# A change to a kernel

A Trainium2 kernel in Tile. Each change is traced through the code before it is run; then its result is given, and at the end why.

## The kernel

This version passes the check below. Parts that the changes do not touch are left out, as marked.

~~~python
from contextlib import ExitStack
import concourse.bass as bass
import concourse.tile as tile
from concourse import mybir
from concourse.masks import make_identity
from concourse._compat import with_exitstack
F32 = mybir.dt.float32
BF = mybir.dt.bfloat16
I32 = mybir.dt.int32
AF = mybir.ActivationFunctionType
ALU = mybir.AluOpType
AX = mybir.AxisListType
PSUM = bass.MemoryType.PSUM
DRAM = bass.MemoryType.DRAM
EPS = 1e-5
def split_edges(n_edges):
    for p in range(128, 0, -1):
        if n_edges % p == 0:
            return p, n_edges // p
@with_exitstack
def general_path(
    ctx: ExitStack,
# ... lines 23 to 34 left out
):
    nc = tc.nc
    P = 128
    N, D = x.shape
    E, A = edge_attr.shape
    L, R = weights.shape[:2]
    NT = (N + P - 1) // P
    NP = NT * P
    K = R * NP
    HI = K // P
    NLAST = N - (NT - 1) * P
    EP, ET = split_edges(E)
    S = P - 1
    T = 4 * ((E // S + 1 + 3) // 4)
    ROWS = T * S + 1
    A1 = A + 1
    W = A + 3
    PAD = float(K + 1)
    DC = D // P
    NB = (R + 1) * DC
    const = ctx.enter_context(tc.tile_pool(name="const", bufs=1))
    dram = ctx.enter_context(tc.tile_pool(name="dram", bufs=1, space=DRAM))
    table = dram.tile([ROWS, W], F32, name="table")
    attr_t = dram.tile([A1, T * P], F32, name="attr_t")
    sums = dram.tile([K, D], F32, name="sums")
    x_mid = [dram.tile([N, D], F32, name=f"x_mid{l}") for l in range(L - 1)]
    def unordered(ins, group, reason):
        tc.declare_no_dep(ins.ins, group=group, reason=reason)
        tc.add_to_no_dep_group(group, ins.ins)
    def after_all(ins, earlier):
        for e in earlier:
            tc.add_manual_dep(ins.ins, e.ins.name, mybir.DependencyInfo(
                mybir.DependencyClass.Sync, mybir.DependencyReason.DATA))
    ident = const.tile([P, P], F32, name="ident")
    make_identity(nc, ident)
    ident_b = const.tile([P, P], BF, name="ident_b")
    nc.vector.tensor_copy(ident_b, ident)
    iota_f = const.tile([P, P], F32, name="iota_f")
    nc.gpsimd.iota(iota_f, pattern=[[1, P]], base=0, channel_multiplier=0,
                   allow_small_or_imprecise_dtypes=True)
    rel = const.tile([P, P], F32, name="rel")
    nc.gpsimd.iota(rel, pattern=[[1, P]], base=0, channel_multiplier=-1,
                   allow_small_or_imprecise_dtypes=True)
    row_f = const.tile([P, 1], F32, name="row_f")
    nc.gpsimd.iota(row_f, pattern=[[1, 1]], base=0, channel_multiplier=1,
                   allow_small_or_imprecise_dtypes=True)
    before = const.tile([P, P], F32, name="before")
    nc.vector.tensor_scalar(before, rel, 0.0, None, op0=ALU.is_gt)
    after = const.tile([P, P], F32, name="after")
    nc.vector.tensor_scalar(after, rel, 0.0, None, op0=ALU.is_lt)
    shift = const.tile([P, P], F32, name="shift")
    nc.vector.tensor_scalar(shift, rel, 1.0, None, op0=ALU.is_equal)
    ones = const.tile([P, P], F32, name="ones")
    nc.vector.memset(ones, 1.0)
    b_sb = const.tile([1, L, D], F32, name="b_sb")
    nc.scalar.dma_start(b_sb, biases[None, :, :])
    ew_sb = const.tile([A1, D], F32, name="ew_sb")
    nc.scalar.dma_start(ew_sb[:A, :], edge_w)
    nc.scalar.dma_start(ew_sb[A:A1, :], edge_b[None, :])
    x0 = const.tile([P, NT, D], F32, name="x0")
# ... lines 95 to 99 left out
    inv = const.tile([P, HI], F32, name="inv")
    src_i = const.tile([P, T], I32, name="src_i")
    seg = const.tile([P, T], F32, name="seg")
    row_i = const.tile([P, T], I32, name="row_i")
    GA = 8
    with tc.tile_pool(name="keys", bufs=1) as keys, tc.tile_pool(name="hot", bufs=3) as hot, \
            tc.tile_pool(name="hist", bufs=1, space=PSUM) as hist_p:
        zero = keys.tile([P, 2048], F32, name="zero")
# ... lines 108 to 114 left out
        pad = keys.tile([P, W], F32, name="pad")
# ... lines 116 to 121 left out
        dst_i = keys.tile([EP, ET], I32, name="dst_i")
        nc.sync.dma_start(dst_i, dst.rearrange("(p t) -> p t", p=EP))
        typ_i = keys.tile([EP, ET], I32, name="typ_i")
        nc.sync.dma_start(typ_i, edge_type.rearrange("(p t) -> p t", p=EP))
        src_e = keys.tile([EP, ET], I32, name="src_e")
        nc.sync.dma_start(src_e, src.rearrange("(p t) -> p t", p=EP))
        lo_i = keys.tile([EP, ET], I32, name="lo_i")
        nc.vector.tensor_scalar(lo_i, dst_i, P - 1, None, op0=ALU.bitwise_and)
        hi_i = keys.tile([EP, ET], I32, name="hi_i")
        nc.vector.tensor_scalar(hi_i, dst_i, 7, None, op0=ALU.arith_shift_right)
        lo = keys.tile([EP, ET], BF, name="lo")
        nc.vector.tensor_copy(lo, lo_i)
        hi = keys.tile([EP, ET], BF, name="hi")
        nc.vector.scalar_tensor_tensor(hi, typ_i, float(NT), hi_i, op0=ALU.mult, op1=ALU.add)
        meta = keys.tile([EP, ET, 3], F32, name="meta")
        nc.vector.memset(meta[:, :, 0], 1.0)
        key = keys.tile([EP, ET], F32, name="key")
        nc.vector.scalar_tensor_tensor(key, typ_i, float(NP), dst_i, op0=ALU.mult, op1=ALU.add)
        nc.vector.tensor_scalar(meta[:, :, 1], key, 1.0, None, op0=ALU.add)
        nc.vector.tensor_copy(meta[:, :, 2], src_e)
        iota_b = keys.tile([P, HI if HI > P else P], BF, name="iota_b")
        nc.gpsimd.iota(iota_b, pattern=[[1, iota_b.shape[1]]], base=0, channel_multiplier=0,
                       allow_small_or_imprecise_dtypes=True)
        before_b = keys.tile([P, P], BF, name="before_b")
        nc.vector.tensor_copy(before_b, before)
        def one_hots(t0, g):
            oh_lo = hot.tile([EP, GA, P], BF, name="oh_lo")
            nc.vector.tensor_tensor(oh_lo[:, :g], iota_b[:EP, None, :P].to_broadcast([EP, g, P]),
                                    lo[:, t0:t0 + g, None].to_broadcast([EP, g, P]), op=ALU.is_equal)
            oh_hi = hot.tile([EP, GA, HI], BF, name="oh_hi")
            nc.vector.tensor_tensor(oh_hi[:, :g], iota_b[:EP, None, :HI].to_broadcast([EP, g, HI]),
                                    hi[:, t0:t0 + g, None].to_broadcast([EP, g, HI]), op=ALU.is_equal)
            return oh_lo, oh_hi
        count_p = hist_p.tile([P, HI], F32, name="count_p")
# ... lines 156 to 161 left out
        count = keys.tile([P, HI], F32, name="count")
        nc.vector.tensor_copy(count, count_p)
        least1 = keys.tile([P, HI], F32, name="least1")
        nc.vector.tensor_scalar(least1, count, 1.0, None, op0=ALU.max)
        nc.vector.reciprocal(inv, least1)
        run_a = keys.tile([P, HI], F32, name="run_a")
        run_b = keys.tile([P, HI], F32, name="run_b")
# ... lines 169 to 175 left out
        first_p = hist_p.tile([P, HI], F32, name="first_p")
        nc.tensor.matmul(first_p, before, count, start=True, stop=False)
        nc.tensor.matmul(first_p, ones, cur, start=False, stop=True)
        first = keys.tile([P, HI], F32, name="first")
        nc.vector.tensor_copy(first, first_p)
        used_p = hist_p.tile([P, HI], F32, name="used_p")
        nc.tensor.matmul(used_p, ident, first, start=True, stop=False, skip_group_check=True)
        place = keys.tile([EP, ET], F32, name="place")
        puts = []
        place_i = keys.tile([EP, ET], I32, name="place_i")
        with tc.tile_pool(name="rank", bufs=3) as rank, \
                tc.tile_pool(name="rank_p", bufs=2, space=PSUM) as rank_p:
            for t0 in range(0, ET, GA):
                g = min(GA, ET - t0)
                rec = rank.tile([EP, GA, W], F32, name="rec", bufs=4)
# ... lines 191 to 194 left out
                for h0 in range(0, g, 4):
                    h = min(4, g - h0)
                    row_p = rank_p.tile([P, 4, P], F32, name="row_p")
# ... lines 198 to 201 left out
                    lo_t = rank.tile([P, 4, P], F32, name="lo_t")
                    nc.vector.tensor_scalar(lo_t[:, :h, :EP], row_p[:, :h, :EP], row_f, None,
                                            op0=ALU.is_equal)
                    same = rank.tile([EP, 4, P], BF, name="same")
# ... lines 206 to 210 left out
                    for i0 in range(0, h, 2):
                        n = min(2, h - i0)
                        at_p = rank_p.tile([EP, 2, HI], F32, name="at_p")
                        for i in range(i0, i0 + n):
                            used = rank.tile([P, HI], F32, name="used", bufs=4)
# ... lines 216 to 223 left out
                        mine = rank.tile([EP, 2, HI], F32, name="mine")
# ... lines 225 to 235 left out
    with tc.tile_pool(name="prep1", bufs=1) as prep1, tc.tile_pool(name="prep", bufs=3) as prep, \
            tc.tile_pool(name="prep_p", bufs=2, space=PSUM) as prep_p:
        key1 = prep1.tile([P, T], F32, name="key1")
        for t0 in range(0, T, GA):
            g = min(GA, T - t0)
            rec = prep.tile([P, GA, W], F32, name="rec_s")
# ... lines 242 to 246 left out
            turned = prep.tile([A1, GA, P], F32, name="turned")
            for h0 in range(0, g, 4):
                h = min(4, g - h0)
                turn_p = prep_p.tile([A1, 4, P], F32, name="turn_p")
# ... lines 251 to 255 left out
        begins = prep1.tile([P, T, 2], F32, name="begins")
        for c0 in range(0, T, 512):
            c1 = min(T, c0 + 512)
            prev_p = prep_p.tile([P, 512], F32, name="prev_p")
# ... lines 260 to 262 left out
            seg_p = prep_p.tile([P, 512], F32, name="prev_p")
# ... lines 264 to 266 left out
        nowhere = prep1.tile([P, 1], F32, name="nowhere")
        nc.vector.tensor_scalar(nowhere, row_f, PAD, None, op0=ALU.add)
        minus = prep1.tile([P, 1], F32, name="minus")
        nc.vector.tensor_scalar(minus, nowhere, 1.0, -1.0, op0=ALU.add, op1=ALU.mult)
        done = prep1.tile([P, 1], F32, name="done")
        nc.vector.tensor_scalar(done, row_f, 0.0, None, op0=ALU.is_gt)
        for c0 in range(0, T, 200):
            c1 = min(T, c0 + 200)
            to_p = prep_p.tile([P, 200, 2], F32, name="to_p")
            for t0 in range(c0, c1, 4):
                h = min(4, c1 - t0)
                oh = prep.tile([P, 4, P], F32, name="oh_seg")
# ... lines 279 to 283 left out
            to = prep.tile([P, 200, 2], F32, name="to")
            nc.vector.tensor_copy(to[:, :c1 - c0], to_p[:, :c1 - c0])
            row_s = prep.tile([P, 200], F32, name="row_s")
# ... lines 287 to 290 left out
    state = ctx.enter_context(tc.tile_pool(name="state", bufs=1))
    x_sb = state.tile([P, NT, D], F32, name="x_sb")
    edge = ctx.enter_context(tc.tile_pool(name="edge", bufs=3))
    wpool = ctx.enter_context(tc.tile_pool(name="wpool", bufs=1))
    node = ctx.enter_context(tc.tile_pool(name="node", bufs=1))
    eps = const.tile([P, 1], F32, name="eps")
    nc.vector.memset(eps, EPS)
    def edge_phase(l, x_rows, readers):
        with tc.tile_pool(name=f"edge_p{l}", bufs=3, space=PSUM) as edge_p:
            last, puts = None, []
            for t0 in range(0, T, 2):
                if t0 % GA == 0:
                    g = min(GA, T - t0)
                    at = edge.tile([A1, GA, P], F32, name="at", bufs=2)
                    nc.sync.dma_start(at[:, :g, :].rearrange("a g p -> a (g p)"),
                                      attr_t[:, t0 * P:(t0 + g) * P])
                xs = edge.tile([P, 2, D], F32, name="xs", bufs=2)
                ew_p = edge_p.tile([P, 2, D], F32, name="ew_p")
# ... lines 309 to 314 left out
                oh = edge.tile([P, 2, P], F32, name="oh")
                nc.vector.tensor_tensor(oh, iota_f[:, None, :].to_broadcast([P, 2, P]),
                                        seg[:, t0:t0 + 2, None].to_broadcast([P, 2, P]), op=ALU.is_equal)
                prod = edge.tile([P, 2, D], F32, name="prod", bufs=2)
                nc.vector.tensor_mul(prod, ew_p, xs)
                msg = edge.tile([P, 2, D], F32, name="msg", bufs=2)
                nc.scalar.activation(msg, prod, AF.Relu)
                sum_p = edge_p.tile([P, 2, D], F32, name="sum_p")
# ... lines 323 to 329 left out
                res = edge.tile([P, 2, D], F32, name="res", bufs=2)
# ... lines 331 to 340 left out
    def load_weights(l):
        w_sb = wpool.tile([P, NB, D], F32, name="w_sb")
        nc.scalar.dma_start(w_sb[:, :R * DC, :], weights[l].rearrange("r (c p) e -> p (r c) e", p=P))
        nc.scalar.dma_start(w_sb[:, R * DC:, :], roots[l].rearrange("(c p) e -> p c e", p=P))
        return w_sb
    def node_phase(l, w_sb, x_in, x_out, puts):
        loads = []
        rows = sums.rearrange("(r c p) d -> c p r d", r=R, p=P)
        with tc.tile_pool(name=f"node_p{l}", bufs=2, space=PSUM) as node_p:
            for c in range(NT):
                n = P if c < NT - 1 else NLAST
                h = node.tile([P, R, D], F32, name="h", bufs=2)
                loads.append(nc.sync.dma_start(h, rows[c]))
                after_all(loads[-1], puts)
                hs = node.tile([P, R, D], F32, name="hs")
                nc.vector.tensor_mul(hs, h, inv[:, c::NT, None].to_broadcast([P, R, D]))
                t_p = node_p.tile([P, NB, P], F32, name="t_p")
                for k in range(NB):
# ... lines 359 to 361 left out
                t_s = node.tile([P, NB, P], F32, name="t_s")
                nc.scalar.activation(t_s[:, :NB // 2], t_p[:, :NB // 2], AF.Copy)
                nc.vector.tensor_copy(t_s[:, NB // 2:], t_p[:, NB // 2:])
                o_p = node_p.tile([P, D], F32, name="o_p")
                for k in range(NB):
                    nc.tensor.matmul(o_p, t_s[:, k, :], w_sb[:, k, :], start=(k == 0), stop=False)
                nc.tensor.matmul(o_p, ones[0:1, :], b_sb[:, l, :], start=False, stop=True)
                nc.vector.scalar_tensor_tensor(x_sb[:, c, :], o_p, 0.0, x_in[:, c, :],
                                               op0=ALU.max, op1=ALU.add)
                if x_out is not None:
                    nc.scalar.dma_start(x_out[c * P:c * P + n, :], x_sb[:n, c, :])
                    continue
                y = node.tile([P, D], F32, name="y")
                nc.vector.tensor_add(y, x_sb[:, c, :], x0[:, c, :])
                stats = node.tile([P, nc.vector.BN_STATS_DIM], F32, name="stats")
                nc.vector.bn_stats(stats, y)
                mv = node.tile([P, nc.vector.BN_AGGR_DIM], F32, name="mv")
                nc.vector.bn_aggr(mv, stats)
                std = node.tile([P, 1], F32, name="std")
                nc.scalar.activation(std, mv[:, 1:2], AF.Sqrt, bias=eps)
                rstd = node.tile([P, 1], F32, name="rstd")
                nc.vector.reciprocal(rstd, std)
                o_s = node.tile([P, D], F32, name="o_s", bufs=2)
                nc.vector.tensor_scalar(o_s, y, mv[:, 0:1], rstd, op0=ALU.subtract, op1=ALU.mult)
                nc.sync.dma_start(out[c * P:c * P + n, :], o_s[:n, :])
        return loads
    readers = zeroed
    for l in range(L):
# ... lines 390 to 393 left out
def ordered_path(ctx, tc, x, attr_laid, A, weights, roots, biases, edge_w, edge_b, out, src, src_i, seg, place_i, consts, x_root,
                 first_rows, node_i):
    nc = tc.nc
    P = 128
    N, D = x.shape
    E = src.shape[0]
    L, R = weights.shape[:2]
    NT = (N + P - 1) // P
    T = (E + P - 1) // P
    T -= T % -2
    U = T // 2
    assert OCT * A == P
    DC = D // P
    WK = R * WIN
    AHEAD = 9
    order, _, moved, least, most = schedule(N, E, 1)
    spans = spans_of(N, E)
    span_of = {u: s for s in spans for u in range(*s)}
    reach = []
    for u, (lo, hi) in enumerate(zip(least, most)):
        if u < order[0]:
            reach.append((ASIDE + lo, ASIDE + hi))
        elif lo // RING == hi // RING:
            reach.append((lo % RING, hi % RING))
        else:
            reach.append((0, RING - 1))
    ident, ones, iota_w = consts
    dram = ctx.enter_context(tc.tile_pool(name="dram_o", bufs=1, space=DRAM))
    x_mid = [dram.tile([N, D], F32, name=f"x_mid{l}") for l in range(L - 1)]
    big = ctx.enter_context(tc.tile_pool(name="big", bufs=1))
    ew_sb = big.tile([P, D], F32, name="ew_sb")
    for j in range(OCT):
        nc.scalar.dma_start(ew_sb[j * A:(j + 1) * A, :], edge_w)
    bias = big.tile([P, 2, D], BF, name="bias")
    with tc.tile_pool(name="bias_s", bufs=1) as bias_s:
        left = bias_s.tile([P, D], F32, name="left")
        nc.scalar.dma_start(left, edge_b[None, :].to_broadcast([P, D]))
        row_i = bias_s.tile([P, 1], I32, name="row_i")
        nc.vector.tensor_copy(row_i, node_i)
        nc.vector.tensor_scalar(row_i, row_i, A - 1, None, op0=ALU.bitwise_and)
        row = bias_s.tile([P, 1], F32, name="row")
        nc.vector.tensor_copy(row, row_i)
        is_row = bias_s.tile([P, PARTS], F32, name="is_row")
        part = bias_s.tile([P, D], BF, name="part")
        rows_of = bias_s.tile([P, D], F32, name="rows_of")
        nc.vector.memset(rows_of, 0.0)
        for k in range(PARTS):
            nc.vector.tensor_scalar(is_row[:, k:k + 1], row, float(k), None, op0=ALU.is_equal)
            nc.vector.tensor_copy(part, left)
            nc.vector.tensor_sub(left, left, part)
            nc.vector.scalar_tensor_tensor(rows_of, part, is_row[:, k:k + 1], rows_of, op0=ALU.mult, op1=ALU.add)
        for i in range(2):
            nc.vector.tensor_copy(bias[:, i, :], rows_of)
    x_all = big.tile([P, NT, D], F32, name="x_all")
    acc = big.tile([P, DC + 1, R, ASIDE + 2 * P + WIN], F32, name="acc")
    inv = big.tile([P, NT, R], F32, name="inv")
    zero = big.tile([P, 1], F32, name="zero_o")
    nc.vector.memset(zero, 0.0)
    eps = big.tile([P, 1], F32, name="eps")
    nc.vector.memset(eps, EPS)
    full_ones = big.tile([P, P], BF, name="full_ones")
    nc.vector.memset(full_ones, 1.0)
    for c in range(DC + 1):
        if c < DC // 2:
            nc.vector.memset(acc[:, c], 0.0)
        else:
            nc.scalar.activation(acc[:, c].rearrange("p r n -> p (r n)"),
                                 zero.to_broadcast([P, R * (ASIDE + 2 * P + WIN)]), AF.Copy)
    nc.vector.memset(x_all[:, NT - 1, :], 0.0)
    for rows_of in x_mid:
        nc.scalar.dma_start(rows_of[:P, :], x_all[:, NT - 1, :])
    came = big.tile([P, 2 * FIRST, P], F32, name="came")
    came_i = came.bitcast(I32)
    edge = ctx.enter_context(tc.tile_pool(name="edge", bufs=2))
    rows = ctx.enter_context(tc.tile_pool(name="rows", bufs=ROWS))
    wpool = ctx.enter_context(tc.tile_pool(name="wpool", bufs=1))
    o_pool = ctx.enter_context(tc.tile_pool(name="o_p", bufs=1, space=PSUM))
    r_pool = ctx.enter_context(tc.tile_pool(name="r_p", bufs=1, space=PSUM))
    at_groups = list(dict.fromkeys(u // GROUP for u in order))
    def first_of(p, n):
        return p == 0 or order[p - 1] // n != order[p] // n
    def last_of(p, n):
        return p == U - 1 or order[p + 1] // n != order[p] // n
    def opens(u):
        p = order.index(u)
        return p == 0 or span_of[order[p - 1]] != span_of[u]
    def closes(u):
        p = order.index(u)
        return p == U - 1 or span_of[order[p + 1]] != span_of[u]
    def load_x(c0):
        n = min(6, NT - 1 - c0)
        if n > 0:
            nc.scalar.dma_start(x_all[:, c0:c0 + n, :], x[c0 * P:(c0 + n) * P, :].rearrange("(c p) d -> p c d", p=P))
        if c0 + 6 >= NT - 1:
            last = N - (NT - 1) * P
            nc.scalar.dma_start(x_all[:last, NT - 1, :], x[N - last:, :])
    def load_root(l):
        r_sb = wpool.tile([P, DC, D], F32, name="r_sb")
        nc.sync.dma_start(r_sb, roots[l].rearrange("(c p) e -> p c e", p=P))
        b_sb = wpool.tile([P, D], F32, name="b_sb")
        nc.sync.dma_start(b_sb, biases[l:l + 1, :].to_broadcast([P, D]))
        return r_sb, b_sb
    def load_at(g):
        at = edge.tile([P, GROUP // OCT, 2, P], F32, name="at", bufs=3)
        nc.sync.dma_start(at.rearrange("p o i e -> p (o i e)"), attr_laid[g])
        return at
    def find_came():
        e = 2 * P * order[0]
        nc.scalar.dma_start(came_i.rearrange("p t e -> p (t e)"),
                            src[e:e + 2 * FIRST * P][None, :].to_broadcast([P, 2 * FIRST * P]))
        for t in range(2 * FIRST):
            nc.vector.tensor_scalar(came[:, t, :], came_i[:, t, :], node_i[:, 0:1], None, op0=ALU.is_equal)
    def layer(l, r_sb, b_sb, ats, early, pools):
        h_pool = pools.enter_context(tc.tile_pool(name="h_p", bufs=2, space=PSUM))
        ew_pool = pools.enter_context(tc.tile_pool(name="ew_p", bufs=OCT, space=PSUM))
        starts = schedule(N, E, LAG)[1]
        moved = schedule(N, E, LAG)[2]
        x_rows = x if l == 0 else x_mid[l - 1]
        w_sb = wpool.tile([P, R * DC, D], F32, name="w_sb")
        CH = DC + 1 if l == 0 else DC
        xs, ew_ps, ohs, h_ps, h_ss, o_ps, rs = {}, {}, {}, {}, {}, {}, {}
        x0s, mvs, oh_bs, t_ss, places = {}, {}, {}, {}, []
        r_next, ats_next, early_next = (None, None), {}, {}
        def gather(u):
            p = order.index(u)
            if p < FIRST:
                xs[u // 2] = early[u // 2]
            else:
                if first_of(p, 2):
                    xs[u // 2] = room(rows, D)
                gather_pair(nc, xs[u // 2], x_rows, src_i, u)
        def pairs_of(q):
            return range(min(2, U - 2 * q))
        def make_ew(o):
            n = min(OCT, U - OCT * o)
            banks = [ew_pool.tile([P, 2, D], F32, name="ew_p") for _ in range(n)]
            for j in range(n):
                ew_ps[OCT * o + j] = banks[j]
                nc.tensor.matmul(banks[j].rearrange("p i d -> p (i d)"), full_ones[j * A:j * A + PARTS, :],
                                 bias[j * A:j * A + PARTS].rearrange("p i d -> p (i d)"), start=True, stop=False)
            for i in range(2):
                for j in range(n):
                    nc.tensor.matmul(banks[j][:, i, :], ats[OCT * o // GROUP][j * A:(j + 1) * A, o % (GROUP // OCT), i, :],
                                     ew_sb[j * A:(j + 1) * A, :], start=False, stop=(i == 1))
        def gather_early(p):
            u = order[p]
            if first_of(p, 2):
                early_next[u // 2] = room(rows, D)
            gather_pair(nc, early_next[u // 2], x_mid[l], src_i, u)
        def complete(q):
            for k in pairs_of(q):
                rest = (r_pool if k else o_pool).tile([P, 2, D], F32, name="r_p" if k else "o_p")
                for i in range(2):
                    nc.tensor.matmul(rest[:, i, :], came[:, 4 * q + 2 * k + i - 2 * order[0], :], x_all[:, 0, :],
                                     start=True, stop=True)
                nc.vector.tensor_add(xs[q][:, k], rest, xs[q][:, k])
        def weigh(q, pairs=None):
            pairs = pairs_of(q) if pairs is None else pairs
            for k in pairs:
                nc.vector.tensor_mul(xs[q][:, k], ew_ps[2 * q + k], xs[q][:, k])
            there = xs[q][:, pairs.start:pairs.stop]
            nc.scalar.activation(there, there, AF.Relu)
        def one_hot(q):
            ohs[q] = edge.tile([P, 4, WK], F32, name="oh", bufs=3)
            n = 2 * len(pairs_of(q))
            for t in range(n):
                nc.vector.tensor_scalar(ohs[q][:, t, :], iota_w, seg[:, 4 * q + t:4 * q + t + 1], None,
                                        op0=ALU.is_equal)
            if l == 0:
                oh_bs[q] = edge.tile([P, 4, WK], BF, name="oh_b", bufs=3)
                nc.scalar.activation(oh_bs[q][:, :n], ohs[q][:, :n], AF.Copy)
        def reduce(u):
            span = span_of[u]
            if opens(u):
                h_ps[span] = h_pool.tile([P, DC + 1, WK], F32, name="h_p")
            if turned(span):
                by_node = h_ps[span].rearrange("p c w -> p (c w)")
                for i in range(2):
                    t = u % 2 * 2 + i
                    nc.tensor.matmul(by_node[:WK, :D], ohs[u // 2][:, t, :], xs[u // 2][:, u % 2, i, :],
                                     start=(i == 0 and opens(u)), stop=(i == 1 and closes(u)), skip_group_check=True)
                    if l == 0:
                        nc.tensor.matmul(by_node[:WK, D:D + 1], oh_bs[u // 2][:, t, :], full_ones[:, 0:1],
                                         start=False, stop=(i == 1 and closes(u)), skip_group_check=True)
                return
            for d in range(CH):
                for i in range(2):
                    nc.tensor.matmul(h_ps[span][:, d, :],
                                     xs[u // 2][:, u % 2, i, d * P:(d + 1) * P] if d < DC else full_ones,
                                     (ohs if d < DC else oh_bs)[u // 2][:, u % 2 * 2 + i, :],
                                     start=(i == 0 and d == 0 and opens(u)), stop=(i == 1 and closes(u)), skip_group_check=True)
        def take(span):
            n = D + 1 if l == 0 else D
            h_ss[span] = edge.tile([P, D + 1], F32, name="h_s", bufs=2)
            nc.scalar.activation(h_ss[span][:WK, :n], h_ps[span].rearrange("p c w -> p (c w)")[:WK, :n], AF.Copy)
        def turn(span):
            for d in range(DC):
                nc.tensor.transpose(h_ps[span][:, d, :], h_ss[span][:WK, d * P:(d + 1) * P], ident[:WK, :WK])
            if l == 0:
                nc.tensor.matmul(h_ps[span][:, DC, :], h_ss[span][:WK, D:D + 1].to_broadcast([WK, P]), ident[:WK, :WK],
                                 start=True, stop=True)
        def add(span):
            u = span[0]
            if places[:1] != [u // 8]:
                u0 = u // 8 * 8
                _, loaded = nc.values_load_multi_w_load_instructions(
                    place_i[0:1, u0:min(u0 + 8, U)], engines=[mybir.EngineType.DVE], min_val=0,
                    max_val=ASIDE + 2 * P - 1, skip_runtime_bounds_check_because="it is a place in acc")
                places[:] = [u // 8, *loaded]
            place = nc.s_assert_within(places[1 + u % 8], *reach[u],
                                       skip_runtime_bounds_check_because="it is a place in acc")
            there = acc[:, :CH, :, bass.ds(place, WIN)]
            nc.vector.tensor_tensor(there, h_ps[span][:, :CH].rearrange("p c (r w) -> p c r w", r=R), there, op=ALU.add)
        def root_turn(c):
            rs[c] = r_pool.tile([P, 2, DC * P], F32, name="r_p")
            for d in range(DC):
                nc.tensor.transpose(rs[c][:, 0, d * P:(d + 1) * P], x_all[:, c, d * P:(d + 1) * P], ident)
        def root_turned(c):
            t_ss[c] = edge.tile([P, DC, P], F32, name="t_s", bufs=1)
            nc.scalar.activation(t_ss[c], rs[c][:, 0, :], AF.Copy)
        def root_mul(c):
            for d in range(DC):
                nc.tensor.matmul(rs[c][:, 1, :], t_ss[c][:, d, :], r_sb[:, d, :], start=(d == 0), stop=(d == DC - 1))
        def root_keep(c):
            nc.vector.tensor_add(x_root[:, at_root[c], :], rs[c][:, 1, :], b_sb)
            if l == L - 1:
                nc.vector.tensor_add(x_all[:, c, :], x_all[:, c, :], x0s[c])
        def node_mul(c, part):
            n = min(P, N - c * P)
            slot = slot_of(c)
            o_p = o_ps[c, part] = (r_pool if part and c < 2 else o_pool).tile(
                [P, 2, D], F32, name="r_p" if part and c < 2 else "o_p")
            for j, r in enumerate(((0,), (1, 2))[part]):
                for d in range(DC):
                    nc.tensor.matmul(o_p[:n, j, :], acc[:, d, r, slot:slot + n], w_sb[:, r * DC + d, :],
                                     start=(d == 0), stop=(d == DC - 1))
            if l == 0 and part == 0:
                for r in range(R):
                    nc.tensor.transpose(o_p[:n, 1, r:r + 1], acc[0:1, DC, r, slot:slot + n], ident[0:1, 0:1])
        def slot_of(c):
            return c % (RING // P) * P if c > 1 else ASIDE + c * P
        def move():
            there = acc[:, :CH, :, ASIDE + P:ASIDE + 2 * P]
            nc.vector.tensor_add(there, there, acc[:, :CH, :, P:2 * P])
        def wrap():
            nc.vector.tensor_add(acc[:, :CH, :, :WIN], acc[:, :CH, :, :WIN], acc[:, :CH, :, RING:ASIDE])
        def clear(slot):
            nc.scalar.activation(acc[:, :CH, :, slot:slot + P],
                                 zero[:, :, None, None].to_broadcast([P, CH, R, P]), AF.Copy)
            if slot == 0:
                nc.scalar.activation(acc[:, :CH, :, RING:ASIDE], zero[:, :, None, None].to_broadcast([P, CH, R, WIN]),
                                     AF.Copy)
        def node_end(c, part):
# ... lines 647 to 652 left out
            for j, r in enumerate(((0,), (1, 2))[part]):
                nc.vector.scalar_tensor_tensor(root, o_p[:n, j, :], inv[:n, c, r:r + 1], root, op0=ALU.mult, op1=ALU.add)
            if part == 0:
                return
            nc.vector.scalar_tensor_tensor(x_all[:n, c, :], root, 0.0, x_all[:n, c, :], op0=ALU.max, op1=ALU.add)
            if l < L - 1:
                nc.sync.dma_start(x_mid[l][c * P:c * P + n, :], x_all[:n, c, :])
                return
            stats = edge.tile([P, nc.vector.BN_STATS_DIM], F32, name="stats")
            nc.vector.bn_stats(stats[:n], x_all[:n, c, :])
            mv = mvs[c] = edge.tile([P, nc.vector.BN_AGGR_DIM + 1], F32, name="mv")
            nc.vector.bn_aggr(mv[:n, :nc.vector.BN_AGGR_DIM], stats[:n])
        def deviate(c):
            n = min(P, N - c * P)
            nc.scalar.activation(mvs[c][:n, 2:3], mvs[c][:n, 1:2], AF.Sqrt, bias=eps[:n])
        def norm(c):
            n = min(P, N - c * P)
            mv = mvs[c]
            nc.vector.reciprocal(mv[:n, 1:2], mv[:n, 2:3])
            nc.vector.tensor_scalar(x_all[:n, c, :], x_all[:n, c, :], mv[:n, 0:1], mv[:n, 1:2],
                                    op0=ALU.subtract, op1=ALU.mult)
            nc.sync.dma_start(out[c * P:c * P + n, :], x_all[:n, c, :])
        def load_x0(c):
            n = min(P, N - c * P)
            x0s[c] = edge.tile([P, D], F32, name="x0", bufs=2)
            if n < P:
                nc.vector.memset(x0s[c], 0.0)
            nc.sync.dma_start(x0s[c][:n, :], x[c * P:c * P + n, :])
        node_at = {s: c for c, s in enumerate(starts)}
        turns_of = [node_at[s] for s in sorted(node_at)]
        at_root = {c: (j + 2 * FIRST) % ROOTS for j, c in enumerate(turns_of)}
        root_at = {}
        for j, c in enumerate(turns_of):
            step = max(3 + int((U - 110) * (1 - (1 - j / NT) ** 0.5)), max(root_at, default=-1) + 4)
            if j >= ROOTS:
                step = max(step, starts[turns_of[j - ROOTS]] + 4)
            assert step + 5 <= starts[c]
            root_at[step] = c
        for it in range(-11, max(starts) + 7):
            def pair(k):
                return order[it + k] if 0 <= it + k < U else None
            if pair(AHEAD) is not None:
                gather(pair(AHEAD))
            if l < L - 1 and 0 <= it + AHEAD - U < FIRST:
                gather_early(it + AHEAD - U)
            if l == 0 and it == 20:
                find_came()
            if pair(AHEAD) is not None and pair(AHEAD) // GROUP not in ats:
                ats[pair(AHEAD) // GROUP] = load_at(pair(AHEAD) // GROUP)
            if l == 0 and it >= -4 and (it + 4) % 20 == 0 and (it + 4) // 20 * 6 < NT - 1:
                load_x((it + 4) // 20 * 6)
            if it == 10:
                nc.sync.dma_start(w_sb, weights[l].rearrange("r (c p) e -> p (r c) e", p=P))
            if l == L - 1 and it + 2 in root_at:
                load_x0(root_at[it + 2])
            if l < L - 1 and it == U - 10:
                r_next = load_root(l + 1)
            if l < L - 1 and U - 10 <= it < U - 8:
                ats_next[at_groups[it - U + 10]] = load_at(at_groups[it - U + 10])
            if pair(0) is not None:
                reduce(pair(0))
            if pair(-1) is not None and closes(pair(-1)) and turned(span_of[pair(-1)]):
                take(span_of[pair(-1)])
            if pair(4) is not None and first_of(it + 4, OCT):
                make_ew(pair(4) // OCT)
            for lag in (LAG + 1, LAG):
                if pair(-lag) is not None and closes(pair(-lag)) and turned(span_of[pair(-lag)]) == (lag > LAG):
                    add(span_of[pair(-lag)])
            if pair(-1) is not None and closes(pair(-1)) and turned(span_of[pair(-1)]):
                turn(span_of[pair(-1)])
            if pair(3) is not None and first_of(it + 3, 2):
                if l > 0 and it + 3 < FIRST:
                    complete(pair(3) // 2)
                if pair(3) // 2 != order[-1] // 2:
                    weigh(pair(3) // 2)
            if pair(3) is not None and pair(3) // 2 == order[-1] // 2:
                weigh(pair(3) // 2, range(pair(3) % 2, pair(3) % 2 + 1))
            if it in root_at:
                root_turn(root_at[it])
# ... lines 732 to 739 left out
            if it - 2 == moved:
                clear(P)
            if it + 1 in node_at and slot_of(node_at[it + 1]) == 0:
                wrap()
            if it in node_at:
# ... lines 745 to 749 left out
            if it - 3 in node_at:
                node_end(node_at[it - 3], 1)
                clear(slot_of(node_at[it - 3]))
            if it - 4 in node_at and l == L - 1:
                deviate(node_at[it - 4])
            if it - 5 in node_at and l == L - 1:
                norm(node_at[it - 5])
            if pair(2) is not None and first_of(it + 2, 2):
                one_hot(pair(2) // 2)
        return (*r_next, ats_next, early_next)
    with tc.manual_schedule():
        state = (*load_root(0), {}, first_rows)
        for l in range(L):
            with ExitStack() as pools:
                state = layer(l, *state, pools)
WIN = 40
RING = 1024
ASIDE = RING + WIN
ROOTS = 24
GROUP = 8
ROWS = 8
LAG = 1
OCT = 4
PARTS = 3
FIRST = 6
ASTRAY = 1024
def spans_of(N, E):
    P = 128
    U = -(-E // (2 * P))
    K = first_pairs(N, E)
    node = lambda e: N * min(1.0, e / E) ** 2
    spans, u = [], 0
    while u < U:
        v = u + 1
        while v < U and v != K:
            wide = node(2 * P * (v + 1)) - node(2 * P * u)
            if wide + 2 + 3 * wide / (2 * P * (v + 1 - u)) ** 0.5 > WIN:
                break
            v += 1
        spans.append((u, v))
        u = v
    return spans
def turned(span):
    return span[0] > 0 and span[1] > span[0] + 1
def first_pairs(N, E):
    P = 128
    U = -(-E // (2 * P))
    done = min(U, -(-int(E * min(1.0, (P / N) ** 0.5)) // (2 * P)) + 4)
    return -(-done // GROUP) * GROUP
def schedule(N, E, lag):
    P = 128
    U = -(-E // (2 * P))
    NT = -(-N // P)
    done = []
    for c in range(NT):
        edges = E * min(1.0, (P * (c + 1) / N) ** 0.5)
        done.append(U if c == NT - 1 else min(U, -(-int(edges) // (2 * P)) + 4))
    K = first_pairs(N, E)
    spans = spans_of(N, E)
    for c in range(NT):
        span = next(s for s in spans if s[1] >= done[c])
        done[c] = span[1] + turned(span)
    order = list(range(K, U)) + list(range(K - 1, -1, -1))
    moved = done[1] - K + lag
    starts = [0] * NT
    step = moved
    for c in range(2, NT):
        step = starts[c] = max(done[c] - K + lag + 1, step + 4)
    whole = U - int(0.55 * K)
    starts[1] = max(whole + lag, step + 4)
    starts[0] = max(U + lag - 1, starts[1] + 4)
    node = lambda e: int(N * min(1.0, max(0.0, e / E)) ** 2)
    least = [node(2 * P * u - ASTRAY) for u in range(U)]
    most = [node(2 * P * u + ASTRAY) for u in range(U)]
    for u, v in spans:
        p = max(order.index(u), order.index(v - 1)) + lag + turned((u, v))
        if u >= K:
            assert all(p <= starts[c] or least[u] >= P * (c + 1) for c in range(2, NT))
            assert p <= moved or least[u] >= 2 * P
            assert all(p < starts[c] or least[u] >= P * c for c in range(8, NT, 8))
            for b in range(RING // P + 1, (most[u] + WIN - 1) // P + 1):
                assert (moved + 2 if b - RING // P == 1 else starts[b - RING // P] + 3) < p
        else:
            assert most[u] <= 2 * P and (p <= starts[1] or most[u] + WIN <= P)
    return order, starts, moved, least, most
def room(rows, D):
    return rows.tile([128, 2, 2, D], F32, name="xs", bufs=ROWS)
def gather_pair(nc, xs, x_rows, src_i, u):
    for i in range(2):
        nc.gpsimd.indirect_dma_start(
            out=xs[:, u % 2, i, :], out_offset=None, in_=x_rows[:, :],
            in_offset=bass.IndirectOffsetOnAxis(ap=src_i[:, 2 * u + i:2 * u + i + 1], axis=0))
@with_exitstack
def kernel_body(ctx, tc, x, src, dst, edge_attr, edge_type, weights, roots, biases, edge_w,
                            edge_b, attr_laid, src_laid, dst_laid, type_laid, out):
    nc = tc.nc
    P = 128
    N, D = x.shape
    E = src.shape[0]
    NT = (N + P - 1) // P
    TC = src_laid.shape[1]
    T = (E + P - 1) // P
    T -= T % -2
    U = T // 2
    WK = 3 * WIN
    K = schedule(N, E, 1)[0][0]
    keep = ctx.enter_context(tc.tile_pool(name="keep", bufs=1))
    ident = keep.tile([P, P], F32, name="ident_o")
    make_identity(nc, ident)
    ones = keep.tile([1, P], F32, name="ones_o")
    nc.vector.memset(ones, 1.0)
    iota_w = keep.tile([P, WK], F32, name="iota_w")
    nc.gpsimd.iota(iota_w, pattern=[[1, WK]], base=0, channel_multiplier=0,
                   allow_small_or_imprecise_dtypes=True)
    node_i = keep.tile([P, 1], F32, name="node_i")
    nc.gpsimd.iota(node_i, pattern=[[0, 1]], base=0, channel_multiplier=1, allow_small_or_imprecise_dtypes=True)
    src_i = keep.tile([P, TC], I32, name="src_io")
    seg = keep.tile([P, TC], F32, name="seg_o")
    place_i = keep.tile([1, U], I32, name="place_i")
    flag = keep.tile([1, 1], I32, name="flag")
    x_root = keep.tile([P, ROOTS, D], F32, name="x_root")
    with tc.tile_pool(name="look", bufs=1) as look, tc.tile_pool(name="look_p", bufs=2, space=PSUM) as look_p, \
            tc.manual_schedule():
        nc.sync.dma_start(src_i, src_laid)
        dst_raw = look.tile([P, TC], I32, name="dst_raw")
        nc.scalar.dma_start(dst_raw, dst_laid)
        typ_raw = look.tile([P, TC], I32, name="typ_raw")
        nc.sync.dma_start(typ_raw, type_laid)
        limits = look.tile([1, 2, U], F32, name="limits")
        nc.gpsimd.iota(limits, pattern=[[2 * ASTRAY, 2], [2 * P, U]], base=-ASTRAY, channel_multiplier=0,
                       allow_small_or_imprecise_dtypes=True)
        ends = look.tile([P, 4], F32, name="ends")
        nc.vector.memset(ends, 0.0)
        base_i = look.tile([1, U + 1], I32, name="base_i")
        nc.vector.memset(base_i, 0)
        nc.vector.tensor_scalar(limits, limits, 0.0, float(E), op0=ALU.max, op1=ALU.min)
# ... lines 886 to 892 left out
        dst_t = look.tile([P, TC], F32, name="dst_t")
        nc.vector.tensor_copy(dst_t, dst_raw)
        base = look.tile([1, U], F32, name="base")
        nc.vector.tensor_scalar(base, dst_t[0:1, 0:2 * U:2], float(N - 1), 0.0, op0=ALU.min, op1=ALU.max)
        base_g = look.tile([1, U], F32, name="base_g")
        nc.vector.tensor_copy(base_g, base)
        for u, v in spans_of(N, E):
            if v > u + 1:
                nc.vector.tensor_copy(base_g[:, u + 1:v], base[:, u:u + 1].to_broadcast([1, v - u - 1]))
        base_p = look_p.tile([P, 512], F32, name="base_p", bufs=1)
        nc.tensor.matmul(base_p[:, :U], ones, base_g, start=True, stop=True)
        nc.vector.tensor_sub(limits[:, 0, :], limits[:, 0, :], base)
        nc.vector.scalar_tensor_tensor(limits[:, 1, :], base, 0.01, limits[:, 1, :], op0=ALU.add, op1=ALU.subtract)
        astray = look.tile([1, 1], F32, name="astray")
        nc.vector.tensor_reduce(astray, limits, AX.XY, ALU.max)
        off = look.tile([P, TC], F32, name="off")
        nc.vector.tensor_tensor(off[:, :2 * U].rearrange("p (u i) -> p u i", i=2),
                                dst_t[:, :2 * U].rearrange("p (u i) -> p u i", i=2),
                                base_p[:, :U, None].to_broadcast([P, U, 2]), op=ALU.subtract)
        tiles, last = divmod(E, P)
        nc.vector.tensor_reduce(ends[:, 0:1], off[:, :tiles], AX.X, ALU.max)
        nc.vector.tensor_reduce(ends[:, 2:3], off[:, :tiles], AX.X, ALU.min)
        if last:
            nc.vector.tensor_copy(ends[:last, 3:4], off[:last, tiles:tiles + 1])
            nc.vector.tensor_copy(ends[:last, 1:2], ends[:last, 3:4])
            nc.vector.tensor_tensor(ends[:last, 2:3], ends[:last, 2:3], ends[:last, 3:4], op=ALU.min)
        beyond = look.tile([P, 1], F32, name="beyond")
        nc.vector.tensor_tensor(beyond, ends[:, 0:1], ends[:, 1:2], op=ALU.max)
        nc.vector.tensor_scalar(beyond, beyond, float(1 - WIN), None, op0=ALU.add)
        nc.vector.scalar_tensor_tensor(beyond, ends[:, 2:3], -1.0, beyond, op0=ALU.mult, op1=ALU.max)
        beyond_p = look_p.tile([1, P], F32, name="beyond_p", bufs=1)
        nc.tensor.transpose(beyond_p, beyond, ident)
        worst = look.tile([1, 1], F32, name="worst")
# ... lines 926 to 928 left out
        typ_t = look.tile([P, TC], F32, name="typ_t")
        nc.vector.tensor_copy(typ_t, typ_raw)
        nc.vector.tensor_copy(base_i[:, :U], base_g)
        ring_i = look.tile([1, U + 1], I32, name="ring_i")
        nc.vector.tensor_scalar(ring_i, base_i, RING - 1, None, op0=ALU.bitwise_and)
        ring = look.tile([1, U + 1], F32, name="ring")
        nc.vector.tensor_copy(ring, ring_i)
        nc.vector.tensor_scalar(ring[:, :K], base_g[:, :K], float(ASIDE), None, op0=ALU.add)
        nc.vector.tensor_copy(place_i, ring[:, :U])
        nc.vector.scalar_tensor_tensor(seg[:, :2 * U], typ_t[:, :2 * U], float(WIN), off[:, :2 * U],
                                       op0=ALU.mult, op1=ALU.add)
    unordered = nc.values_load(flag[0:1, 0:1], min_val=0, max_val=1)
    with tc.If(unordered == 0):
        ordered_path(tc, x, attr_laid, edge_attr.shape[1], weights, roots, biases, edge_w, edge_b, out, src, src_i, seg, place_i,
                     (ident, ones, iota_w), x_root, first_rows, node_i)
    with tc.If(unordered > 0):
        general_path(tc, x, src, dst, edge_attr, edge_type, weights, roots, biases, edge_w, edge_b, out)
_INS = ['x', 'src', 'dst', 'edge_attr_32', 'edge_type_3', 'L0_gnn_weights', 'L0_gnn_roots',
        'L0_gnn_biases', 'L0_gnn_edge_w', 'L0_gnn_edge_b']
def laid_out(inputs):
    import numpy as _np
    P = 128
    attr = _np.asarray(inputs["edge_attr_32"])
    E, A = attr.shape
    U = -(-E // (2 * P))
    G = -(-U // GROUP)
    rows = _np.zeros((G * GROUP * 2 * P, A), attr.dtype)
    rows[:E] = attr
    laid = rows.reshape(G, GROUP // OCT, OCT, 2, P, A).transpose(0, 2, 5, 1, 3, 4)
    out = {"attr_laid": _np.ascontiguousarray(laid).reshape(G, OCT * A, 2 * GROUP // OCT * P)}
    for name, pad in (("src", 0), ("dst", 0), ("edge_type_3", 1000)):
        a = _np.full(U * 2 * P, pad, _np.asarray(inputs[name]).dtype)
        a[:E] = inputs[name]
        out[name + "_laid"] = _np.ascontiguousarray(a.reshape(2 * U, P).T)
    return out
def kernel(**inputs):
    import numpy as _np
    import concourse.bacc as _bacc
    import concourse.tile as _tile
    from concourse import mybir as _mybir
    from concourse.bass_utils import run_bass_kernel_spmd as _run
    nc = _bacc.Bacc("TRN2", target_bir_lowering=False, num_devices=1, dynamic_dma_scratch_size=4096)
    arrays, args = {}, []
    for name in _INS:
        a = _np.ascontiguousarray(inputs[name])
        arrays[f"in_{name}_dram"] = a
        args.append(nc.dram_tensor(f"in_{name}_dram", a.shape, _mybir.dt.from_np(a.dtype),
                                   kind="ExternalInput").ap())
    for name, a in laid_out(inputs).items():
        arrays[f"in_{name}_dram"] = a
        args.append(nc.dram_tensor(f"in_{name}_dram", a.shape, _mybir.dt.from_np(a.dtype),
                                   kind="ExternalInput").ap())
    shape = tuple(inputs["x"].shape)
    args.append(nc.dram_tensor("out_0_dram", shape, _mybir.dt.float32, kind="ExternalOutput").ap())
    with _tile.TileContext(nc) as tc:
        kernel_body(tc, *args)
    r = _run(nc, [arrays], core_ids=[0])
    return r.results[0]["out_0_dram"]
~~~

## The check

Each version is built for the chip and then run in the instruction-level simulator with its race detector on. The run must end, and the outputs must be finite and agree with the reference within bounds. A version can fail by a data race, a semaphore race, a deadlock, NaN or inf, wrong values, a read of memory that it has not written, or a refusal by the build. The simulator fills memory that was never written with NaN and refuses most reads of bytes that still belong to an earlier tile. Tile gives a tile its slot at its first write; tiles of one tag take their slots in the order in which the code first writes them, while other ready work may be reordered; a deadlock over slots is found when the kernel is built. The race detector takes semaphore waits and drains, with what follows from them, as order. Queue order serves between TensorE's matmuls and transposes, except in the row-tile case below; on another engine it does not order a compute instruction's write after an earlier compute instruction's read, whatever the distance. It also counts as data races, when nothing orders them, two engines on one PSUM bank and 32-partition quadrant, reads included; two matmuls from different row tiles of one tiling mode into one bank and quadrant; and two Pool instructions in which different Q7 cores both read or both write the same 16 partitions, the cores being counted from each operand's start partition. A wait on an engine's compute instruction covers its earlier compute instructions. Most reads of SBUF or PSUM bytes last written under another tensor's name are refused, padding included.

## Change 1, to the kernel above

~~~diff
--- before.py
+++ after.py
@@ -402,7 +402,7 @@
     T = (E + P - 1) // P
     T -= T % -2
     U = T // 2
-    assert OCT * A == P
+    assert A < P // 2
     DC = D // P
     WK = R * WIN
     AHEAD = 9
@@ -421,29 +421,14 @@
     dram = ctx.enter_context(tc.tile_pool(name="dram_o", bufs=1, space=DRAM))
     x_mid = [dram.tile([N, D], F32, name=f"x_mid{l}") for l in range(L - 1)]
     big = ctx.enter_context(tc.tile_pool(name="big", bufs=1))
+    HALF = P // 2
     ew_sb = big.tile([P, D], F32, name="ew_sb")
-    for j in range(OCT):
-        nc.scalar.dma_start(ew_sb[j * A:(j + 1) * A, :], edge_w)
-    bias = big.tile([P, 2, D], BF, name="bias")
-    with tc.tile_pool(name="bias_s", bufs=1) as bias_s:
-        left = bias_s.tile([P, D], F32, name="left")
-        nc.scalar.dma_start(left, edge_b[None, :].to_broadcast([P, D]))
-        row_i = bias_s.tile([P, 1], I32, name="row_i")
-        nc.vector.tensor_copy(row_i, node_i)
-        nc.vector.tensor_scalar(row_i, row_i, A - 1, None, op0=ALU.bitwise_and)
-        row = bias_s.tile([P, 1], F32, name="row")
-        nc.vector.tensor_copy(row, row_i)
-        is_row = bias_s.tile([P, PARTS], F32, name="is_row")
-        part = bias_s.tile([P, D], BF, name="part")
-        rows_of = bias_s.tile([P, D], F32, name="rows_of")
-        nc.vector.memset(rows_of, 0.0)
-        for k in range(PARTS):
-            nc.vector.tensor_scalar(is_row[:, k:k + 1], row, float(k), None, op0=ALU.is_equal)
-            nc.vector.tensor_copy(part, left)
-            nc.vector.tensor_sub(left, left, part)
-            nc.vector.scalar_tensor_tensor(rows_of, part, is_row[:, k:k + 1], rows_of, op0=ALU.mult, op1=ALU.add)
-        for i in range(2):
-            nc.vector.tensor_copy(bias[:, i, :], rows_of)
+    at_bufs = [big.tile([P, GROUP, P], F32, name=f"at{k}") for k in range(3)]
+    for i in range(2):
+        nc.scalar.dma_start(ew_sb[i * HALF:i * HALF + A, :], edge_w)
+        nc.scalar.dma_start(ew_sb[i * HALF + A:i * HALF + A + 1, :], edge_b[None, :])
+        for at in at_bufs:
+            nc.vector.memset(at[i * HALF + A:i * HALF + A + 1], 1.0)
     x_all = big.tile([P, NT, D], F32, name="x_all")
     acc = big.tile([P, DC + 1, R, ASIDE + 2 * P + WIN], F32, name="acc")
     inv = big.tile([P, NT, R], F32, name="inv")
@@ -494,8 +479,10 @@
         nc.sync.dma_start(b_sb, biases[l:l + 1, :].to_broadcast([P, D]))
         return r_sb, b_sb
     def load_at(g):
-        at = edge.tile([P, GROUP // OCT, 2, P], F32, name="at", bufs=3)
-        nc.sync.dma_start(at.rearrange("p o i e -> p (o i e)"), attr_laid[g])
+        at = at_bufs.pop(0)
+        at_bufs.append(at)
+        for i in range(2):
+            nc.sync.dma_start(at[i * HALF:i * HALF + A].rearrange("p k e -> p (k e)"), attr_laid[g, i])
         return at
     def find_came():
         e = 2 * P * order[0]
@@ -504,8 +491,8 @@
         for t in range(2 * FIRST):
             nc.vector.tensor_scalar(came[:, t, :], came_i[:, t, :], node_i[:, 0:1], None, op0=ALU.is_equal)
     def layer(l, r_sb, b_sb, ats, early, pools):
-        h_pool = pools.enter_context(tc.tile_pool(name="h_p", bufs=2, space=PSUM))
-        ew_pool = pools.enter_context(tc.tile_pool(name="ew_p", bufs=OCT, space=PSUM))
+        h_pool = pools.enter_context(tc.tile_pool(name="h_p", bufs=3, space=PSUM))
+        ew_pool = pools.enter_context(tc.tile_pool(name="ew_p", bufs=3, space=PSUM))
         starts = schedule(N, E, LAG)[1]
         moved = schedule(N, E, LAG)[2]
         x_rows = x if l == 0 else x_mid[l - 1]
@@ -524,17 +511,12 @@
                 gather_pair(nc, xs[u // 2], x_rows, src_i, u)
         def pairs_of(q):
             return range(min(2, U - 2 * q))
-        def make_ew(o):
-            n = min(OCT, U - OCT * o)
-            banks = [ew_pool.tile([P, 2, D], F32, name="ew_p") for _ in range(n)]
-            for j in range(n):
-                ew_ps[OCT * o + j] = banks[j]
-                nc.tensor.matmul(banks[j].rearrange("p i d -> p (i d)"), full_ones[j * A:j * A + PARTS, :],
-                                 bias[j * A:j * A + PARTS].rearrange("p i d -> p (i d)"), start=True, stop=False)
+        def make_ew(u):
+            ew_ps[u] = ew_pool.tile([P, 2, D], F32, name="ew_p")
             for i in range(2):
-                for j in range(n):
-                    nc.tensor.matmul(banks[j][:, i, :], ats[OCT * o // GROUP][j * A:(j + 1) * A, o % (GROUP // OCT), i, :],
-                                     ew_sb[j * A:(j + 1) * A, :], start=False, stop=(i == 1))
+                rows_of = slice(i * HALF, i * HALF + A + 1)
+                nc.tensor.matmul(ew_ps[u][:, i, :], ats[u // GROUP][rows_of, u % GROUP, :], ew_sb[rows_of, :],
+                                 start=(i == 0), stop=(i == 1), skip_group_check=True)
         def gather_early(p):
             u = order[p]
             if first_of(p, 2):
@@ -713,8 +695,8 @@
                 reduce(pair(0))
             if pair(-1) is not None and closes(pair(-1)) and turned(span_of[pair(-1)]):
                 take(span_of[pair(-1)])
-            if pair(4) is not None and first_of(it + 4, OCT):
-                make_ew(pair(4) // OCT)
+            if pair(5) is not None:
+                make_ew(pair(5))
             for lag in (LAG + 1, LAG):
                 if pair(-lag) is not None and closes(pair(-lag)) and turned(span_of[pair(-lag)]) == (lag > LAG):
                     add(span_of[pair(-lag)])
@@ -769,8 +751,6 @@
 GROUP = 8
 ROWS = 8
 LAG = 1
-OCT = 4
-PARTS = 3
 FIRST = 6
 ASTRAY = 1024
 def spans_of(N, E):
@@ -790,7 +770,7 @@
         u = v
     return spans
 def turned(span):
-    return span[0] > 0 and span[1] > span[0] + 1
+    return span[0] > 0
 def first_pairs(N, E):
     P = 128
     U = -(-E // (2 * P))
@@ -954,8 +934,8 @@
     G = -(-U // GROUP)
     rows = _np.zeros((G * GROUP * 2 * P, A), attr.dtype)
     rows[:E] = attr
-    laid = rows.reshape(G, GROUP // OCT, OCT, 2, P, A).transpose(0, 2, 5, 1, 3, 4)
-    out = {"attr_laid": _np.ascontiguousarray(laid).reshape(G, OCT * A, 2 * GROUP // OCT * P)}
+    laid = rows.reshape(G, GROUP, 2, P, A).transpose(0, 2, 4, 1, 3)
+    out = {"attr_laid": _np.ascontiguousarray(laid).reshape(G, 2, A, GROUP * P)}
     for name, pad in (("src", 0), ("dst", 0), ("edge_type_3", 1000)):
         a = _np.full(U * 2 * P, pad, _np.asarray(inputs[name]).dtype)
         a[:E] = inputs[name]
~~~

### Trace

1. The hunks, in order.
- The assert changes from `OCT * A == P` to `A < P // 2`.
- The setup of `bias`/`bias_s` goes. `ew_sb` now holds two copies of `edge_w` plus `edge_b`, at rows 0.. and 64... Three `at_bufs` of `[P, GROUP, P]` F32 appear in `big`, with ones rows at A and 64+A.
- `load_at` rotates `at_bufs` and issues two DMAs.
- Pools: `h_p` goes from 2 to 3 banks, `ew_p` from 4 to 3.
- `make_ew` works per pair, with two matmuls into one tile, one from each half of the partitions.
- The call moves from `pair(4)` with `first_of` to `pair(5)` on every trip.
- `OCT` and `PARTS` go. `turned` becomes `span[0] > 0`.
- The host layout of `attr_laid` becomes `[G, 2, A, GROUP * P]`.

2. Shapes. The passing assert gives 4·A = 128, so A = 32, and 32 < 64 holds. The host reshape `(G, 8, 2, 128, 32)` with transpose `(0, 2, 4, 1, 3)` gives `(G, 2, 32, 8, 128)`, then `[G, 2, 32, 1024]`. `attr_laid[g, i]` is `[32, 1024]`, and the target `at[i * HALF:i * HALF + A]` flattened is 32 rows of 8·128. They match. Edge tile i of pair u lands at half i, index `u % GROUP`, which is what `make_ew` reads.

3. Are all 33 rows written before the matmul? Rows 0..31 and 64..95 of `at` come from the two DMAs. Rows 32 and 96 come from `memset(at[i * HALF + A:i * HALF + A + 1], 1.0)`, and no DMA overwrites them. In `ew_sb`, rows 0..31 and 64..95 are `edge_w`; rows 32 and 96 are `edge_b`. The product is attr·edge_w + edge_b, the value the three bfloat16 bias parts gave before. The unwritten rows 33..63 and 97..127 are not in `slice(i * HALF, i * HALF + A + 1)`.

4. Do three attribute buffers suffice? A group is loaded at `pair(AHEAD)`, nine positions ahead, and last read five ahead by `make_ew`. The first load is at it = -9 and its first use at it = -5. In mid-run, position 16's group goes to the third buffer at it = 7 and position 24's to the first at it = 15. The first group's last use was position 7 at it = 2. At the layer's end the loads at it = U-10 and U-9 take the next two buffers. The second of these reuses that of the group before the last, whose final position U-9 was computed at it = U-14. The reads precede the reload in program order, and Tile tracks the dependence on the named tile.

5. Does PSUM fit? The pools are `o_p` 1, `r_p` 1, `h_p` 3 and `ew_p` 3, eight banks in all. `[P, 2, D]` F32 must fit one bank, so D is at most 256; each tile is padded to a bank. That is exactly 8.

6. Do three `ew_p` slots deadlock? At trip `it`, `make_ew` for position it+5 precedes `weigh` of positions it+3 and it+4. Live tiles are it+3, it+4, it+5: three. The earlier pair was weighed at it-2. Where U is odd, a lone position p is weighed at it = p-3 and the next two one trip later, so at most three remain live. At the end, pairs 1 and 0 are weighed singly. This closes.

7. Do three `h_p` slots suffice with one-pair spans turned? A span reduced at trip s is taken and turned at s+1 and added at s+2. Its slot is still held when the trip s+2 `reduce` opens another, so three are live. The fourth opens at s+3, after the add in code order. Span 0 stays unturned and is added one trip after it closes.

8. The schedule shifts too: `done[c] = span[1] + turned(span)` grows for one-pair spans, and p gains one in the asserts of `schedule`. N and E are not printed, so the asserts and `step + 5 <= starts[c]` cannot be evaluated. Both sides move together for the starts but not for the fixed `moved + 2` comparisons, where a larger p only helps. Some residual risk of a build stop remains, unproven.

9. SBUF: `at` grew from 3·2048 to 3·4096 bytes per partition, +6144, less up to 1024 for `bias`. N is not known, so no total can be formed.

10. The matmuls of `make_ew`. For u with i = 0, the operands are rows 0..32: 33 rows starting at partition 0, beyond a 32-row tile, so a 64-row tile at row 0. With i = 1, they are rows 64..96: again 33 rows, a 64-row tile at row 64. Both starts are legal and both instructions use the same tiling mode, with different row tiles.

11. Where do they write? `ew_ps[u][:, 0, :]` and `ew_ps[u][:, 1, :]` are column halves of one tile of at most 2048 bytes, hence one bank. The output covers all 128 partitions, so all four quadrants are shared. Disjoint columns do not help: the Trainium skill's page "PSUM — Partial Sum Buffer" guards by bank × quadrant and reports that two TensorE writes from different row tiles of one mode into one bank and quadrant raise the collision.

12. Does anything order the two? They are consecutive on TensorE. No other engine's result lies between them: the second needs `ats`, `ew_sb` and the same slot, all available to the first. Queue order is what is left, and the check excludes it across row tiles. Could Tile add a wait? Its automatic bank tracking leaves two TensorE instructions to queue order and does not cover row tiles of one bank. `skip_group_check=True` concerns accumulation groups and adds no wait.

13. Did the old code meet the same condition? It did not inside a quartet: `banks[j]` received the bias from `full_ones[j * A:...]` and both i from `ats[...][j * A:(j + 1) * A]`, all row tile j. Different row tiles went to different banks. The new code breaks that pairing for every u.

14. First occurrence: it = -5, `make_ew(order[0])`, layer 0. i = 0 writes the first bank of `ew_p` from row tile 0, and i = 1 writes the same bank from row tile 64 directly behind. It repeats for each pair in each layer. The `start=True` of i = 0 clears bits over that same bank while i = 1 may be running, so the accumulate state shares the exposure.

15. Weighing. Data layout, ones rows, buffer rotation, PSUM count and slot lifetimes all close. The schedule asserts are an open but unsupported risk. The pair of matmuls in `make_ew` is a conflict on every schedule, since no wait lies between them. The forecast is a data race between two row tiles in one PSUM bank.

Verdict before the run: it fails with a data race (chance of passing: 9 in 100).

### Result

The version failed with a data race.

~~~text
PsumBankConflict: PSUM bank conflict (core 0): PE WRITE(ew_p_313) and the earlier PE WRITE(ew_p_313) both use PSUM bank 5, partitions 0-31, and nothing orders them: the earlier instruction is PE instruction #3 and engine PE is only synchronized with PE instructions through #2. PSUM collision: two Tensor Engine matmuls from different row tiles (stationary operands at SBUF partitions 0 and 64, tiling mode 64x128) write the same PSUM bank quadrant (partitions 0-127 and 0-127) without ordering. The PE array runs different row tiles of one tiling mode concurrently; on trn2 this is NRT error 1004 (PSUM_COLLISION) at 4 or more fp32 columns per matmul and silently wrong sums at 1-2 columns.
Prior Instruction I-314 :  PE Matmult wait:S[DVE_49]>=89 out=[dt.float32@ew_p_313_set:[[512, 128], [1, 256]]] in=[dt.float32@ew_sb_253_set:[[256, 33], [1, 256]], dt.float32@at0_254_set:[[1024, 33], [1, 128]]] start_tensor_calc=True stop_tensor_calc=False tile_size=(64, 128) tile_position=(0, 0)  update:S[PE_49]++1
Current Instruction I-315 :  PE Matmult wait:S[DVE_49]>=92 out=[dt.float32@ew_p_313_set+256:[[512, 128], [1, 256]]] in=[dt.float32@ew_sb_253_set+16384:[[256, 33], [1, 256]], dt.float32@at0_254_set+65536:[[1024, 33], [1, 128]]] start_tensor_calc=False stop_tensor_calc=True tile_size=(64, 128) tile_position=(64, 0)  update:S[PE_49]++1
~~~

## Trying a fix

Steps 10 to 12 found this fault: I-314 and I-315 are the `i = 0` and `i = 1` matmuls into `ew_p_313`, bank 5, from SBUF partitions 0 and 64. Both matmuls of a pair need one row tile, so the half must follow the pair's parity.

~~~diff
--- before.py
+++ after.py
@@ -515,6 +515,6 @@
             ew_ps[u] = ew_pool.tile([P, 2, D], F32, name="ew_p")
             for i in range(2):
-                rows_of = slice(i * HALF, i * HALF + A + 1)
-                nc.tensor.matmul(ew_ps[u][:, i, :], ats[u // GROUP][rows_of, u % GROUP, :], ew_sb[rows_of, :],
+                rows_of = slice(u % 2 * HALF, u % 2 * HALF + A + 1)
+                nc.tensor.matmul(ew_ps[u][:, i, :], ats[u // GROUP][rows_of, u % GROUP // 2 * 2 + i, :], ew_sb[rows_of, :],
                                  start=(i == 0), stop=(i == 1), skip_group_check=True)
         def gather_early(p):
@@ -935,5 +935,5 @@
     rows = _np.zeros((G * GROUP * 2 * P, A), attr.dtype)
     rows[:E] = attr
-    laid = rows.reshape(G, GROUP, 2, P, A).transpose(0, 2, 4, 1, 3)
+    laid = rows.reshape(G, GROUP // 2, 2, 2, P, A).transpose(0, 2, 5, 1, 3, 4)
     out = {"attr_laid": _np.ascontiguousarray(laid).reshape(G, 2, A, GROUP * P)}
     for name, pad in (("src", 0), ("dst", 0), ("edge_type_3", 1000)):
~~~

Each `ew_p` tile is now written from one row tile, where queue order serves. A later pair from the other half gets the slot only after `tensor_mul` has read both columns, and that read waited for both matmuls. The host array keeps shape `[G, 2, A, GROUP * P]`, and index `u % GROUP // 2 * 2 + i` matches its new axes. SBUF and PSUM totals stay. A fault hidden behind this early stop, such as one in the one-pair turned spans, is the remaining risk. Chance of passing: 85 in 100.

The patched version passed the check.

The run confirms that two matmuls of one pair from one row tile pass, though the version was not run on a chip. The patch cures the fault and gives up only the overlap of the two halves inside a pair. Against "Both matmuls of a pair need one row tile, so the half must follow the pair's parity": one fixed half for both matmuls would also keep row tiles apart, and so would a bank for each half, though that needs smaller pool counts, since all eight banks are taken. No one-pair turned span showed a fault.

## Why change 1 failed

The deciding rule is in the message and in the Trainium skill's PSUM page: different row tiles of one mode may not write one bank and quadrant unordered. In the kernel before the change `banks[j]` received its bias and both attribute products from row tile `j`, so queue order served. A chip would be harmed (not run): with 256 columns per matmul, the message and the skill page give error 1004.

The trace in hindsight. Steps 10 to 12 decided it. Step 12 is false at "No other engine's result lies between them" and at "all available to the first": the second matmul also needs row 96 of its attribute buffer, set three memsets later, hence 92 against 89. Step 15 repeats this with "since no wait lies between them"; a Vector wait does, but it does not order the pair. Step 8's "Both sides move together for the starts" fails for the term `whole + lag` in `starts[1]`. The doubts of steps 8 and 9 are settled: the failing version was already built and simulated, and the patched version, which keeps the same `turned`, buffers and pool counts, passed.

To carry over. When a change splits a matmul's operands over different partition starts, list the row tile of every matmul that writes each PSUM bank; a wait on another engine between two of them orders them only if it follows from the first one's completion.
